# A change to a kernel

A Trainium2 kernel in raw Bass. Each change is traced through the code before it is run; then its result is given, and at the end why.

## The inputs

The reference program's inputs, by name, type and shape:

~~~text
L0_attn_x: float32 [4, 1024, 128]
L0_attn_ln_gamma: float32 [128]
L0_attn_ln_beta: float32 [128]
L0_attn_w_qkv: float32 [128, 384]
L0_attn_b_qkv: float32 [384]
L0_attn_w_out: float32 [128, 128]
L0_attn_b_out: float32 [128]
L0_ffn_Wg_s: float32 [256, 128]
L0_ffn_Wu_s: float32 [256, 128]
L0_ffn_Wd_s: float32 [128, 256]
L0_ffn_Wg: float32 [8, 256, 128]
L0_ffn_Wu: float32 [8, 256, 128]
L0_ffn_Wd: float32 [8, 128, 256]
L0_ffn_Wr: float32 [8, 128]
L0_ffn_rb: float32 [8]
L1_attn_Wq: float32 [2048, 128]
L1_attn_Wk: float32 [2048, 128]
L1_attn_Wv: float32 [2048, 128]
L1_attn_Wo: float32 [128, 2048]
L1_attn_lambda_q1: float32 [8, 128]
L1_attn_lambda_k1: float32 [8, 128]
L1_attn_lambda_q2: float32 [8, 128]
L1_attn_lambda_k2: float32 [8, 128]
L1_attn_rms_scale: float32 [256]
L1_ffn_w_gate: float32 [352, 128]
L1_ffn_w_up: float32 [352, 128]
L1_ffn_w_down: float32 [128, 352]
~~~

## The kernel

This version passes the check below. Parts that the changes do not touch are left out, as marked.

~~~python
import math
from collections import Counter
from contextlib import ExitStack
import concourse.bass as bass
from concourse import mybir
ALU = mybir.AluOpType
ACT = mybir.ActivationFunctionType
AX = mybir.AxisListType.X
F32 = mybir.dt.float32
F32R = mybir.dt.float32r
I32 = mybir.dt.int32
B, T, C = 4, 1024, 128
NT = T // 128
A_EARLY = 124384
SB_END = 229344
SCALE = float(8.0 ** -0.5)
NU = 4 * B
# ... lines 18 to 26 left out
NJ = 4 * B
# ... lines 28 to 32 left out
    def wait_ge(self, name, value):
        if value > self.seen.get(name, 0):
            self.seen[name] = value
            self.e.wait_ge(self.sems[name], value)
class Ring:
    def __init__(self, slots):
        self.slots, self.i = slots, 0
    def take(self):
        self.i += 1
        return self.slots[(self.i - 1) % len(self.slots)]
class Plan:
    def __init__(self):
        self.steps, self.clock, self.due, self.bank = [], 0, {}, {}
        self.user, self.before = {}, {}
    def do(self, *step):
        self.steps.append(step)
    def on(self, banks, *step):
        self.bank[step] = banks[0]
        self.before[step] = list(dict.fromkeys(self.user[k] for k in banks if k in self.user))
        for k in banks:
            self.user[k] = step
        self.steps.append(step)
    def later(self, slots, *step):
        self.due.setdefault(self.clock + slots, []).append(step)
    def tick(self):
        self.clock += 1
        self.steps += self.due.pop(self.clock, ())
class Tally:
    def __init__(self, plan, signals, read):
        self.plan, self.read = plan, read
        self.value, self.by, self.end = {}, {}, Counter()
        self.place, self.rises = {}, {}
        for place, step in enumerate(plan.steps):
            self.place[step] = place
            made = signals[step[0]]
            for name, by in (made(*step[1:]) if callable(made) else made).items():
                if by:
                    self.end[name] += by
                    self.value[name, step], self.by[name, step] = self.end[name], by
                    self.rises.setdefault(name, []).append((place, self.end[name]))
    def at(self, name, *step, i=None):
        return name, self.value[name, step] - (0 if i is None else self.by[name, step] - i)
    def now(self, name, *step):
        rises, first, end = self.rises.get(name, []), 0, len(self.rises.get(name, []))
        while first < end:
            mid = (first + end) // 2
            first, end = (mid + 1, end) if rises[mid][0] < self.place[step] else (first, mid)
        return name, rises[first - 1][1] if first else 0
    def freed(self, *step):
        return [self.at(*t) for before in self.plan.before[step] for t in self.read[before[0]](*before[1:])]
# ... lines 83 to 88 stand in the diff
    "choose": lambda b: [(1 + k // 3, ("choose_step", b, k)) for k in range(15)],
    "c_turn_x": lambda b, c: [(1, ("c_turn_low", b, c))],
    "c_project": lambda v: [(1, ("c_project_low", v))],
    "turn_weights": lambda k: [(1, ("turn_weights_low", k))],
    "d_turn_x": lambda j: [(1, ("d_turn_low", j))],
    "gate": lambda j, i: [(1, ("gate_factor", j, i))],
}
def project_signals(u, w, c):
    out = {"a_qk_pe": 1, "a_tq": 1}
    if u == 0 and (w == 1 or c == 0):
        out |= {"a_first_dve": 3}
    else:
        out |= {"a_th": 2, "a_qs": 1}
    return out
def snapped(on_dve):
    return lambda i: {"d_q": 1} if i < 7 or i == 9 else {"d_qd": 1} if on_dve else {"d_qp": 1}
ON_DVE, ON_POOL = snapped(True), snapped(False)
SIGNALS = {
    "one": {"a_z": 1},
    "first": {"a_first_dve": 45, "a_first_pool": 4, "a_first_act": 6, "a_wh": 1, "a_ws": 1},
    "turn_h": lambda b, c: {"a_hT_pe": 1, "a_hT_act": 2, "a_hh" if b else "a_first_dve": 1},
    "first_hn": {"a_first_dve": 3, "a_first_act": 2},
    "project": project_signals,
    "residual": {"a_xn": 2},
    "values": {"a_v_pe": 1, "a_v_dve": 4},
    "ln_stats": {"ln": 2},
    "ln_gather": lambda who, b, k: {"ln": 5, "ln_rs": 1} if k else {"ln": 4},
    "ln_apply": {"ln_apply": 2},
    "row1": {"a_nm": 1},
    "row2": {"a_mt_pe": 1, "a_mt_act": 2},
    "row2_low": lambda u, c: {"a_mt_dve": 1, f"a_mdma{u % 3}_{c}": 128},
    "maxima": {"a_max_pe": 1, "a_max_dve": 1},
    "scores": {"a_st": 1, "a_exp": 1},
    "sums": lambda u, hs: {"a_pv": 1, "a_oe": 1} if hs % 8 == 7 else {"a_pv": 1},
    "divide": {"a_ot_pe": 1, "a_rc": 1, "a_on": 1},
    "turn_o": {"a_oc_pe": 1, "a_oc_act": 1},
# ... lines 125 to 143 left out
    "scale": {"c_wsc": 2},
# ... lines 145 to 185 left out
READ = {
    "turn_h": lambda *a: [("a_hT_act", "turn_h", *a)],
    "project": lambda *a: [("a_tq", "project", *a)],
    "values": lambda *a: [("a_v_dve", "values", *a)],
    "row2": lambda *a: [("a_mt_act", "row2", *a)],
    "maxima": lambda *a: [("a_max_dve", "maxima", *a)],
    "scores": lambda *a: [("a_exp", "scores", *a)],
    "sums": lambda u, hs: [("a_oe", "sums", u, 15)],
    "divide": lambda *a: [("a_on", "divide", *a)],
    "turn_o": lambda *a: [("a_oc_act", "turn_o", *a)],
    "out_project": lambda *a: [("a_add", "out_project", *a)],
    "m_turn_x": lambda *a: [("b_xl", "m_turn_x", *a)],
    "route": lambda *a: [("b_r", "route", *a)],
    "spread": lambda *a: [("b_cw_act", "spread", *a)],
    "item": lambda n: [("b_sg", "item", n), ("b_hf", "product", n)],
    "down": lambda n: [("b_y", "down", n + 2 * NE - 1)],
    "finish": lambda *a: [("b_add", "finish", *a)],
    "small2": lambda: [("c_lmn", "small2")],
    "fold": lambda h: [("c_wm", "fold", h)],
    "c_turn_x": lambda *a: [("c_xT", "c_turn_x", *a)],
    "c_project": lambda v: [("c_T", "c_project", v)],
    "score": lambda *a: [("c_ex", "exponent", *a)],
    "turn": lambda *a: [("c_dl", "low", *a)],
    "output": lambda n: [("c_yg", "output", n)],
    "pv": lambda p, part: [("c_yl", "pv", p, 3)],
    "turn_weights": lambda k: [("d_wth", "turn_weights", k)],
    "turn_down": lambda: [("d_hT", "turn_down")],
    "d_turn_x": lambda j: [("d_xh", "d_turn_x", j)],
    "gate": lambda *a: [("d_g", "gate_factor", *a)],
    "up": lambda *a: [("d_h", "up", *a)],
    "d_turn_h": lambda *a: [("d_hT", "d_turn_h", *a)],
    "d_down": lambda j: [("d_add", "d_down", j)],
    "l_turn_x": lambda i: [("d_xl", "l_turn_x", i)],
    "l_gate": lambda i: [("d_g", "l_silu", i)],
    "l_up": lambda i: [("d_h", "l_times", i)],
    "l_down": lambda i: [("d_add", "l_down", i)],
# ... lines 222 to 236 stand in the diff
        for slots, s in FOLLOWS.get(step[0], lambda *a: ())(*step[1:]):
            p.later(slots, *s)
    hooks = {}
# ... lines 240 to 253 stand in the diff
    for c in range(2):
        hook(2 + c, 5, "values", 0, c)
    for u in range(NU):
        b, gr = divmod(u, 4)
        s0 = 8 * u
        if gr == 1 and b + 1 < B:
            for i, f in enumerate(norm("x", b + 1) + norm("xn", b + 1)):
                hook(s0, 5 * i + 4 * (i // 10), *f)
            for c in range(2):
                hook(s0 + 15 + c, 3, "turn_h", b + 1, c)
                hook(s0 + 19 + c, 7, "values", b + 1, c)
        if u + 1 < NU:
            for i, (w, c) in enumerate(((1, 0), (1, 1), (0, 0), (0, 1))):
                hook(s0 + 2 + i, 1, "project", u + 1, w, c)
        for c in range(2):
            hook(s0 + 3 + 4 * c, 7, "row1", u, c)
            hook(s0 + 4 + 4 * c, 5, "row2", u, c)
        e0 = s0 + LAG0
        for r in range(2):
            hook(e0 + 5 + 4 * r, 4, "divide", u, r)
            if gr == 3:
                hook(e0 + 6 + 4 * r, 7, "turn_o", b, r)
                hook(e0 + 7 + 4 * r, 5, "out_project", b, r)
    def prepare(b):
        return norm("x1", b) + [("m_turn_x", b, 0), ("m_turn_x", b, 1), ("route", b, 0), ("route", b, 1),
                                ("choose", b), ("spread", b)]
    ahead = [[] for _ in range(64)]
    ahead[0].append(("small_weights",))
    for n in range(NE):
        ahead[5 * n + 2 if n > 2 else n].append(("load", n))
        ahead[16 + 5 * n].append(("split", n))
    for at, step in zip((*range(10, 30, 2), 33, 36, 40, 42, 45, 58), prepare(0)):
        ahead[at].append(step)
    ahead = iter(ahead)
    for s in range(8 * NU + LAG0 + 2):
        for i in range(8):
# ... lines 290 to 300 stand in the diff
                else:
                    p.do("sums", up, m_p)
            for step in hooks.get((s, i), ()):
                put(step)
            if ue == NU - 1:
                for step in next(ahead, ()):
                    put(step)
            p.tick()
# ... lines 309 to 315 stand in the diff
        hooks.setdefault(n, []).append(step)
    for k, step in enumerate(tail):
        hook(2 * k + 1, *step)
    for q in range(2 * B):
        hook(18 * q + 22, "finish", q)
    for b in range(1, B):
        m = 36 * (b - 1)
        for k, step in zip((*range(2, 12), 14, 16, 18, 20, 21, 27), prepare(b)):
            hook(m + k, *step)
        hook(m + 30, "load_cw", b, 0)
        hook(m + 37, "load_cw", b, 1)
    inside = [(16, ("small",)), (19, ("small_exp",)), (24, ("small2",))]
    at = [30, 33, 44, 66, 69, 80, 102, 105]
    for h, n in enumerate(at):
        inside += [(at[h - 2] + 1 if h > 1 else 8 + h, ("c_load", h)), (n - 2, ("scale", h)), (n, ("fold", h))]
    for n, step in zip((*range(110, 120), 132, 134), norm("x2", 0) + [("c_turn_x", 0, 0), ("c_turn_x", 0, 1)]):
        inside.append((n, step))
    inside += [(137, ("c_project", 0)), (138, ("keep_x", 0, None))]
    for n, step in sorted(inside, key=lambda o: o[0]):
        hook(n, *step)
    def experts(n):
        if n < NITEM:
            p.on(pairs.take(), "item", n)
        if 0 < n <= NITEM:
            p.do("halves", n - 1)
        if n < NITEM:
            p.do("product", n)
        if 0 <= n - LAG < NITEM:
            if (n - LAG) % (2 * NE) == 0:
                p.on([6], "down", n - LAG)
            else:
                p.do("down", n - LAG)
        for step in hooks.get(n, ()):
            put(step)
# ... lines 350 to 353 left out
    slots = Ring([(0, 1), (2, 3)])
    ring.slots, ring.i = [4, 5, 7], 0
# ... lines 356 to 370 left out
        for k, step in enumerate(norm("x2", b)):
# ... lines 372 to 382 left out
        at = {NJ - 3: (0, 1, 1.5, 6, 8, 10, 12, 14, 14.5, 19, 20, 22),
              NJ - 2: (-1, 0, 1.5, 5, 6, 6.5, 7, 7.5)}.get(j, (0, 1, 1.5, 6, 8, 10, 12, 14, 14.5, 19, 20, 32))
# ... lines 385 to 389 left out
    for n, step in sorted(out, key=lambda o: o[0]):
        if step[0] in RINGED:
# ... lines 392 to 394 left out
    for n in range(NTAU + 48):
        for s in range(2):
            if 3 <= n < NTAU + 3:
                on_ring("turn", n - 3, s)
            if n < NTAU:
                p.on(slots.take(), "score", n, s)
# ... lines 401 to 407 left out
            for step in early.get(n + s / 2, ()):
                put(step)
            if s and 7 <= n < NTAU + 7:
                on_ring("output", n - 7)
            if 5 <= n < NTAU + 5:
                pair, part = (n - 5) // 2, 2 * ((n - 5) % 2) + s
                if part == 0:
                    p.on([6], "pv", pair, part)
# ... lines 416 to 419 left out
            for step in late.get(n + s / 2, ()):
                put(step)
            p.tick()
    ring.slots = ring.slots + [0, 1, 2, 3]
# ... lines 424 to 427 left out
    for i in range(2):
        on_ring("d_turn_h", NJ - 2, i)
    on_ring("d_down", NJ - 2)
    for i in range(2):
        on_ring("l_turn_x", i)
    for i in range(2):
        on_ring("l_gate", i)
        on_ring("l_up", i)
# ... lines 436 to 442 left out
    for i in range(2):
        on_ring("d_turn_h", NJ - 1, i)
    for i in range(2):
        on_ring("l_down", i)
    return p
def memory(nc, io):
    m = Ctx()
    where, top = {}, 16512
    def put(name, shape, dt, offset):
        t = nc.alloc_sbuf_tensor_at(name, shape, dt, offset=offset)
        where[t.name] = name, shape, offset
        return t
    def sb(name, shape, dt=F32):
        nonlocal top
        t = put(name, shape, dt, top)
        top += (4 * math.prod(shape[1:]) + 31) // 32 * 32
        return t
    def plain(t):
        name, shape, offset = where[t.name]
        return nc.alloc_sbuf_tensor_at(name + "_f", shape, F32, offset=offset)
    m.xres = sb("xres", [128, 4 * NT, 128])
    m.ident_t = sb("ident", [128, 128])
    m.ident = m.ident_t[:, :]
    m.st = sb("ln_st", [128, NT, 6])
    m.mv = sb("ln_mv", [128, NT, 2])
    m.ve = sb("ln_ve", [128, NT])
    m.rs = sb("ln_rs", [128, NT])
    m.mh = sb("ln_mh", [128, NT])
    m.xn = sb("xn", [128, NT, 128])
    free_from = top
    m.Ks, m.Qs = [None] * 3, [None] * 3
    for i in (1, 2):
# ... lines 475 to 481 stand in the diff
    m.wqkh = sb("a_wqkh", [128, 2, 4, 128], F32R)
    m.wqkl = sb("a_wqkl", [128, 2, 4, 128], F32R)
    m.wv = sb("a_wv", [128, 128])
    assert top <= A_EARLY, top
# ... lines 486 to 492 stand in the diff
    m.OT = sb("a_OT", [128, T])
    m.Oa = sb("a_Oa", [128, NT, 128])
    m.Oc = sb("a_Oc", [128, T])
    m.wo = sb("a_wo", [128, 128])
    m.bqk = sb("a_bqk", [128, 2, 4])
    m.msk = sb("a_msk", [128, 2])
    m.gb = sb("a_gb", [128, 2])
    m.bvo = sb("a_bvo", [128, 2, 128])
    m.mx2 = [sb(f"a_mx{i}", [128, 2, 4, 4, 2]) for i in range(2)]
    m.nm0 = [[sb(f"a_nm{i}_{c}", [128, 16]) for c in range(2)] for i in range(2)]
    m.mT = [[sb(f"a_mT{i}_{c}", [16, 2, 128], F32R) for c in range(2)] for i in range(2)]
    m.rc = [sb(f"a_rc{i}", [128, 4, 4]) for i in range(2)]
    m.nb = sb("a_nb", [128, NT])
    assert top <= SB_END, top
    top = free_from
    m.wh = sb("b_wh", [128, NE, 768], F32R)
    m.wl = sb("b_wl", [128, NE, 768], F32R)
    b_stg = top
    m.stg = [sb(f"b_stg{i}", [128, 768]) for i in range(3)]
    top = b_stg + 2 * 5120
    m.xh, m.xl = [None] * 2, [None] * 2
    for i in range(2):
        m.xh[i] = sb(f"b_xh{i}", [128, T], F32R)
        m.xl[i] = sb(f"b_xl{i}", [128, T], F32R)
    m.wr = sb("b_wr", [128, 8])
    m.wrh = sb("b_wrh", [128, 8], F32R)
    m.wrl = sb("b_wrl", [128, 8], F32R)
# ... lines 520 to 556 left out
    m.X = [[sb(f"c_{n}0", [128, T], F32R) for n in ("xth", "xtl")]]
    m.xkh, m.xkl = [sb("c_" + n, [128, T], F32R) for n in ("xkh", "xkl")]
    assert top <= A_EARLY + 16384
    top = free_from
    m.P1 = [[sb(f"c_P0_{i}", [128, T]) for i in range(4)], [sb("c_P1_0", [128, T])]]
    m.X.append([sb(f"c_{n}1", [128, T], F32R) for n in ("xth", "xtl")])
    m.P1[1] += [sb(f"c_P1_{i}", [128, T]) for i in range(1, 4)]
# ... lines 564 to 569 left out
    m.DT = [[sb(f"c_DT{l}_{i}", [128, 8, 256], F32R) for l in range(2)] for i in range(2)]
# ... lines 571 to 601 left out
def a_early_free(v):
    return [v.at("a_st", "scores", 14, 15, 1), v.at("a_qk_pe", "project", 15, 0, 1),
            v.at("a_v_dve", "values", 3, 1), v.at("a_xn", "residual", 3), v.at("a_hT_pe", "turn_h", 3, 1)]
def a_free(v, *step):
    return [v.at("a_oe", "sums", NU - 1, 7), v.at("a_oe", "sums", NU - 1, 15), v.at("a_st", "scores", NU - 1, 15, 1),
            v.now("a_add", *step), v.now("a_rc", *step)]
def scalar_engine(e, w, v, m):
    at, P = v.at, m.P8
    def bank(*step):
        return P[:, v.plan.bank[step], :]
    def normed(dst, src, t):
        e.activation(dst[:, t, :], src[:, t, :], ACT.Identity, bias=m.nb[:, t:t + 1],
                     scale=m.rs[:, t:t + 1]).then_inc(m.S["a_first_act"])
# ... lines 615 to 630 left out
        normed(m.hn, m.xn, 7)
    def turn_h(b, c):
        ps = bank("turn_h", b, c)
        cs = slice(512 * c, 512 * c + 512)
        for dst in (m.hTh[b % 2], m.hT):
            w.wait_ge(*at("a_hT_pe", "turn_h", b, c))
            w.wait_ge("a_w", 112)
            if b:
                w.wait_ge(*at("a_v_dve", "values", b - 1, 1))
            if b > 1:
                w.wait_ge(*at("a_qk_pe", "project", 4 * b - 5, 0, 1))
            if b:
                w.wait_ge(*at("a_hh" if b > 1 else "a_first_dve", "turn_h", b - 1, c))
            e.activation(dst[:, cs], ps, ACT.Identity, bias=m.gb[:, 1:2],
                         scale=m.gb[:, 0:1]).then_inc(m.S["a_hT_act"])
    def project(u, wh, c):
        gr, k = u % 4, projects.index((u, wh, c))
        w.wait_ge(*at("a_qk_pe", "project", u, wh, c))
        if k > 1:
            uu, ww, cc = projects[k - 2]
            w.wait_ge(*at("a_first_dve" if uu == 0 and (ww, cc) != (0, 1) else "a_qs", "project", uu, ww, cc))
        e.activation(m.tq[k % 2][:, :], bank("project", u, wh, c), ACT.Identity,
                     bias=m.bqk[:, wh, gr:gr + 1]).then_inc(m.S["a_tq"])
    projects = [s[1:] for s in v.plan.steps if s[0] == "project"]
    def row2(u, c):
        ps, t = bank("row2", u, c), m.mT[u % 2][c]
        w.wait_ge(*at("a_mt_pe", "row2", u, c))
        if u > 1:
# ... lines 659 to 671 stand in the diff
            w.wait_ge(*at("a_pv", "sums", u, hs))
            if u:
                w.wait_ge(*at("a_ot_pe", "divide", u - 1, c))
            e.activation(m.OT[:, 512 * c:512 * c + 512], P[:, 4, :], ACT.Copy).then_inc(m.S["a_oe"])
    def turn_o(b, r):
        w.wait_ge(*at("a_oc_pe", "turn_o", b, r))
        if b:
            w.wait_ge(*at("a_op_pe", "out_project", b - 1, r))
        e.activation(m.Oc[:, 512 * r:512 * r + 512], bank("turn_o", b, r), ACT.Copy).then_inc(m.S["a_oc_act"])
    def m_turn_x(b, c):
        w.wait_ge(*at("b_xT_pe", "m_turn_x", b, c))
        if b > 1:
            w.wait_ge(*at("b_up", "item", 36 * (b - 2) + 35))
        if b == 0:
            for t in a_early_free(v):
                w.wait_ge(*t)
        e.activation(m.xh[b % 2][:, 512 * c:512 * c + 512], bank("m_turn_x", b, c), ACT.Copy).then_inc(m.S["b_xh"])
    def choose(b):
        w.wait_ge(*at("b_r", "route", b, 1))
        e.activation(m.rt[1][:, :, :], m.rt[0][:, :, :], ACT.Exp, scale=-1.0).then_inc(m.S["b_r_act"])
    def spread(b):
        w.wait_ge(*at("b_cw_pe", "spread", b))
        if b:
            w.wait_ge(*at("b_cwd", "spread", b - 1))
        e.activation(m.cwT[:, :], bank("spread", b)[0:64, 0:128], ACT.Copy).then_inc(m.S["b_cw_act"])
    def item(n):
        w.wait_ge(*at("b_gate", "item", n))
        if n > 2:
# ... lines 700 to 708 left out
    def down(n):
        q, k = divmod(n, 2 * NE)
        if k == 2 * NE - 1:
# ... lines 712 to 714 left out
            e.activation(m.yT[:, :], P[:, 6, :], ACT.Copy).then_inc(m.S["b_y"])
    def small_exp():
        w.wait_ge(*at("c_lam", "small", i=2))
        e.activation(m.le[:, :], m.le[:, :], ACT.Exp).then_inc(m.S["c_lam_act"])
    def small2():
        w.wait_ge(*at("c_lam_pe", "small2"))
        e.activation(m.nlam[:, :], bank("small2")[:, 0:8], ACT.Copy, scale=-1.0).then_inc(m.S["c_lmn"])
    def fold(h):
        ps, a = bank("fold", h), m.cstg[h % 2]
# ... lines 724 to 726 left out
        e.activation(m.mhi[:, h, :], ps[:, 0:256], ACT.Copy, scale=float(128.0 ** -0.5)).then_inc(m.S["c_wma"])
# ... lines 728 to 731 left out
    def c_turn_x(b, c):
        ps, cs = bank("c_turn_x", b, c), slice(512 * c, 512 * c + 512)
# ... lines 734 to 743 left out
    def keep_x(b, part):
# ... lines 745 to 750 left out
        for c in range(2) if part is None else [part]:
            cs = slice(512 * c, 512 * c + 512)
            e.activation(m.xkh[:, cs], xv[:, cs], ACT.Copy).then_inc(m.S["c_xk"])
    def c_project(n):
        ps = bank("c_project", n)
# ... lines 756 to 764 left out
    def exponent(n, s):
        u, t = divmod(n, 8)
        k = v.plan.bank["score", n, s]
# ... lines 768 to 774 left out
        e.activation(m.P1[s][n % 4][:, :], P[:, k:k + 2, :].rearrange("p c k -> p (c k)"), ACT.Exp,
                     bias=m.nm[:, n % 4, s:s + 1],
                     accum_out=m.sm[u % 2][:, s, t:t + 1]).then_inc(m.S["c_ex"])
    def turn(n, half):
        p, o = n // 2, 128 * (n % 2)
        w.wait_ge(*at("c_tr", "turn", n, half))
# ... lines 781 to 784 left out
        e.activation(m.DT[p % 2][0][:, 4 * half:4 * half + 4, o:o + 128],
                     bank("turn", n, half).rearrange("p (t q) -> p t q", t=4), ACT.Copy).then_inc(m.S["c_dh"])
    def pv(p, part):
        if part == 3:
# ... lines 789 to 791 left out
            e.activation(m.Yh[p % 2][:, :], P[:, 6, 0:256], ACT.Copy).then_inc(m.S["c_yh"])
    def output(n):
        u, t = divmod(n, 8)
        ps = bank("output", n)
# ... lines 796 to 819 left out
        ps = bank("d_turn_x", j)
# ... lines 821 to 826 left out
    def tanh(ps, i):
        e.activation(m.h[:, i, :], ps[:, 0:NF], ACT.Tanh, scale=0.5).then_inc(m.S["d_sg"])
# ... lines 829 to 848 left out
    parts = dict(first=first, first_hn=first_hn, turn_h=turn_h, project=project, row2=row2, scores=scores, sums=sums,
                 turn_o=turn_o, m_turn_x=m_turn_x, choose=choose, spread=spread, item=item, halves=halves, down=down,
# ... lines 851 to 854 left out
    for kind, *a in v.plan.steps:
        if kind in parts:
            parts[kind](*a)
def norm_places(v):
    order = list(dict.fromkeys(s[1:3] for s in v.plan.steps if s[0] == "ln_stats"))
# ... lines 860 to 863 left out
def norm_apply(e, w, v, m, who, b, k):
    at = v.at
# ... lines 866 to 874 left out
    elif who == "xn":
        w.wait_ge(*at("a_hT_pe", "turn_h", b - 1, 1))
    elif who == "x1":
# ... lines 878 to 881 left out
    elif b == 0:
        w.wait_ge(*at("b_xT_pe", "m_turn_x", B - 1, 1))
    elif b == 1:
# ... lines 885 to 893 left out
def quant_tiles(m, kind, j):
# ... lines 895 to 898 left out
    elif kind == "xq":
        r, src, i, first, nb = 128, m.fx[:, :, :].rearrange("p i d -> p (i d)"), 0, 0, 16
    elif kind == "hq":
        r, src, i, first, nb = 128, m.h[:, :, :].rearrange("p i d -> p (i d)"), 1, 0, 44
    elif kind == "lxq":
# ... lines 904 to 910 left out
def quant_snap(e, w, v, m, kind, j, i):
    _, _, _, tn, tc, _, _ = quant_tiles(m, kind, j)
# ... lines 913 to 917 left out
def vector_engine(e, w, v, m):
    at, P = v.at, m.P8
    before_norm = norm_places(v)
    def bank(*step):
        return P[:, v.plan.bank[step], :]
    def first_stats(src, h, done):
# ... lines 924 to 928 left out
        c = slice(4 * h, 4 * h + 4)
        w.wait_ge("a_first_dve", done + 8)
        e.tensor_scalar(m.ve[:, c], m.mv[:, c, 1], 1e-5, None, ALU.add).then_inc(m.S["a_first_dve"])
    def first_apply(src, dst, h, power):
        c = slice(4 * h, 4 * h + 4)
# ... lines 934 to 959 left out
    def ln_stats(who, b, k):
        src, _ = norm_tiles(m, who, b)
        if who == "x":
            w.wait_ge(f"x{b}", 16)
        elif who == "xn":
            w.wait_ge(*at("ln_apply", "ln_apply", "x", b, 3))
        elif who == "x1":
# ... lines 967 to 987 left out
    def ln_apply(who, b, k):
        if on_vector(who, b):
            norm_apply(e, w, v, m, who, b, k)
    def turn_h(b, c):
        cs = slice(512 * c, 512 * c + 512)
        if b == 0:
            w.wait_ge(*at("a_hT_act", "turn_h", b, c))
            e.tensor_tensor(m.hTl[0][:, cs], m.hT[:, cs], m.hTh[0][:, cs].bitcast(F32),
                            ALU.subtract).then_inc(m.S["a_first_dve"])
    def values(b, r):
        dst = m.Vp[b % 2][:, 0:NT * 144].rearrange("p (t h d) -> p t h d", t=NT, d=9)[:, 4 * r:4 * r + 4, :, 0:8]
        src = bank("values", b, r).rearrange("p (t h d) -> p t h d", t=4, d=8)
        bv = m.bvo[:, 0, :].rearrange("p (h d) -> p h d", d=8)
        w.wait_ge(*at("a_v_pe", "values", b, r))
        w.wait_ge(*at("a_z", "one", b % 2))
        if b > 1:
            w.wait_ge(*at("a_pv", "sums", 4 * b - 5, 15))
        for i in range(4):
            e.tensor_tensor(dst[:, i], src[:, i], bv, ALU.add).then_inc(m.S["a_v_dve"])
    def project(u, wh, c):
        if (u, wh) != (0, 1) and (u, c) != (0, 0):
            return
        q, cs, s = projects.index((u, wh, c)) % 2, slice(512 * c, 512 * c + 512), m.S["a_first_dve"]
        w.wait_ge(*at("a_tq", "project", u, wh, c))
        e.tensor_scalar(m.th[q][:, :].bitcast(F32R), m.tq[q][:, :], 1.0, 0.0, ALU.mult, ALU.add).then_inc(s)
        w.wait_ge(*at("a_first_dve", "project", u, wh, c, i=1))
        e.tensor_scalar(m.th[q][:, :], m.th[q][:, :], m.msk[:, wh:wh + 1], 0.0, ALU.mult, ALU.add).then_inc(s)
# ... lines 1015 to 1026 stand in the diff
        if u > 1:
            w.wait_ge(*at("a_mt_pe", "row2", u - 2, c))
        e.tensor_reduce(m.nm0[u % 2][c][:, :], m.mx2[u % 2][:, c].rearrange("p j t h -> p (j t) h"), AX, ALU.max,
                        negate=True).then_inc(m.S["a_nm"])
    def row2_low(u, c):
        t = m.mT[u % 2][c]
        w.wait_ge(*at("a_mt_act", "row2", u, c))
        e.tensor_tensor(t[:, 1, :], t[:, 1, :].bitcast(F32), t[:, 0, :].bitcast(F32),
                        ALU.subtract).then_inc(m.S["a_mt_dve"])
    def divide(u, r):
        b, gr = divmod(u, 4)
        vw = bank("divide", u, r).rearrange("p (t j d) -> p t j d", t=4, j=4)
        w.wait_ge(*at("a_ot_pe", "divide", u, r))
        e.reciprocal(m.rc[r][:, :, :], vw[:, :, :, 8]).then_inc(m.S["a_rc"])
        w.wait_ge(*at("a_rc", "divide", u, r))
        if b:
            w.wait_ge(*at("a_oc_pe", "turn_o", b - 1, r))
        e.tensor_tensor(m.Oa[:, 4 * r:4 * r + 4, 32 * gr:32 * gr + 32].rearrange("p t (j d) -> p t j d", j=4),
                        vw[:, :, :, 0:8], m.rc[r][:, :, :].unsqueeze(3).to_broadcast([128, 4, 4, 8]),
                        ALU.mult).then_inc(m.S["a_on"])
    def out_project(b, r):
        xs = m.xres[:, 8 * b + 4 * r:8 * b + 4 * r + 4, :].rearrange("p t c -> p (t c)")
        w.wait_ge(*at("a_op_pe", "out_project", b, r))
        w.wait_ge(*at("a_xn", "residual", b))
        e.tensor_tensor(xs, bank("out_project", b, r), xs, ALU.add).then_inc(m.S["a_add"])
    def small_weights():
        w.wait_ge("b_w", 48)
        for t in a_early_free(v):
# ... lines 1055 to 1064 left out
    def m_turn_x(b, c):
        cs = slice(512 * c, 512 * c + 512)
# ... lines 1067 to 1075 left out
    def choose_step(b, k):
# ... lines 1077 to 1083 left out
        elif k == 1:
            e.reciprocal(R[1], R[1]).then_inc(s)
        elif k in (2, 8):
            e.tensor_reduce(M[0], R[1] if k == 2 else R[3], AX, ALU.max).then_inc(s)
        elif k in (3, 9):
            e.tensor_tensor(R[2] if k == 3 else R[4], R[1] if k == 3 else R[3], wide[0], ALU.is_equal).then_inc(s)
        elif k in (4, 10):
            one = R[2] if k == 4 else R[4]
            e.tensor_tensor(one, one, W8, ALU.mult).then_inc(s)
        elif k in (5, 11):
            e.tensor_reduce(M[1], R[2] if k == 5 else R[4], AX, ALU.max).then_inc(s)
        elif k in (6, 12):
            e.tensor_tensor(R[2] if k == 6 else R[4], W8, wide[1], ALU.is_equal).then_inc(s)
        elif k == 7:
            e.scalar_tensor_tensor(out=R[3], in0=R[2], scalar=-2.0, in1=R[1], op0=ALU.mult, op1=ALU.add).then_inc(s)
        elif k == 13:
# ... lines 1100 to 1104 left out
    def product(n):
# ... lines 1106 to 1115 left out
        e.tensor_tensor(m.hf[n % 3][:, :], m.sg[n % 3][:, :], P[:, v.plan.bank["item", n] + 1, :],
# ... lines 1117 to 1142 left out
    def scale(h):
# ... lines 1144 to 1149 left out
        ps, a = bank("fold", h), m.cstg[h % 2]
# ... lines 1151 to 1160 left out
    def c_turn_low(b, c):
        cs = slice(512 * c, 512 * c + 512)
# ... lines 1163 to 1165 left out
    def keep_x(b, part):
        xv = m.xn[:, :, :].rearrange("p t d -> p (t d)")
        for k, c in enumerate(range(2) if part is None else [part]):
            cs = slice(512 * c, 512 * c + 512)
# ... lines 1170 to 1172 left out
    def score(n, s):
        k = v.plan.bank["score", n, s]
# ... lines 1175 to 1177 left out
        e.tensor_reduce(m.nm[:, n % 4, s:s + 1], P[:, k:k + 2, :].rearrange("p c k -> p (c k)"), AX, ALU.max,
                        negate=True).then_inc(m.S["c_nm"])
    def combine(n):
# ... lines 1181 to 1190 left out
        if n == NTAU - 1:
            p0, p1 = [m.P1[s][n % 4][:, 0:T // 2] for s in range(2)]
# ... lines 1193 to 1196 left out
    def low(n, half):
        p, o = n // 2, 128 * (n % 2)
        hi, lo = [m.DT[p % 2][l][:, 4 * half:4 * half + 4, o:o + 128] for l in range(2)]
        w.wait_ge(*at("c_dh", "turn", n, half))
        e.tensor_tensor(lo, bank("turn", n, half).rearrange("p (t q) -> p t q", t=4), hi.bitcast(F32),
                        ALU.subtract).then_inc(m.S["c_dl"])
    def pv(p, part):
        if part == 3:
# ... lines 1205 to 1207 left out
            e.tensor_tensor(m.Yl[p % 2][:, :], P[:, 6, 0:256], m.Yh[p % 2][:, :].bitcast(F32),
                            ALU.subtract).then_inc(m.S["c_yl"])
    def factor(u, first, end):
        r = slice(first, end)
# ... lines 1212 to 1235 left out
    def quant(kind, j, i):
# ... lines 1237 to 1242 left out
        if i == 0:
# ... lines 1244 to 1248 left out
            elif kind == "xq":
                w.wait_ge(*at("d_ln", "norm2", j))
            elif kind == "hq":
                w.wait_ge(*at("d_h", "up", j, 1))
            elif kind == "lxq":
# ... lines 1254 to 1265 left out
        elif i == 2:
            e.reciprocal(mx, sc).then_inc(s)
        elif i == 3:
            e.tensor_scalar(mx, mx, 1.0 - 2.0 ** -23, None, ALU.mult).then_inc(s)
        elif i == 4:
            e.tensor_tensor(blk(tn), blk(src), wide(mx), ALU.mult).then_inc(s)
        elif i == 5:
            e.tensor_scalar(tc.bitcast(I32), tn.bitcast(I32), 0x7F800000, None, ALU.bitwise_and).then_inc(s)
        elif i == 6:
# ... lines 1275 to 1324 left out
    def l_norm():
        j, s, two = NJ - 1, m.S["d_ln"], range(2)
        for i in two:
            w.wait_ge(*at("c_add", "add", 2 * j + 1, 3, i=1 + i))
            e.bn_stats(m.fst[:, i, :], m.xres[:, 2 * j + i, :]).then_inc(s)
        for i in two:
# ... lines 1331 to 1333 left out
        for i in two:
            w.wait_ge(*at("d_ln", "l_norm", i=3 + i))
            e.tensor_scalar(m.fvr[:, 0, i:i + 1], m.fmv[:, i, 1:2], 1e-5, None, ALU.add).then_inc(s)
        for i in two:
# ... lines 1338 to 1356 left out
    parts = dict(first=first, first_hn=first_hn, ln_stats=ln_stats, ln_gather=ln_gather, ln_apply=ln_apply,
                 turn_h=turn_h, values=values, project=project, maxima=maxima, row1=row1, row2_low=row2_low,
                 divide=divide, out_project=out_project, small_weights=small_weights, split=split, m_turn_x=m_turn_x,
                 route=route, choose_step=choose_step, product=product, halves=halves, finish=finish, small=small,
                 small_exp=small_exp, scale=scale, fold=fold, c_turn_low=c_turn_low, keep_x=keep_x, score=score,
# ... lines 1362 to 1365 left out
    for kind, *a in v.plan.steps:
        if kind in ("wq", "xq", "hq", "lxq", "lhq"):
            quant(kind, *a)
        elif kind in parts:
            parts[kind](*a)
def tensor_engine(e, w, v, m):
    at, P, ident = v.at, m.P8, m.ident
    def bank(*step):
        for t in v.freed(*step):
            w.wait_ge(*t)
        return P[:, v.plan.bank[step], :]
    def turn_h(b, c):
        ps = bank("turn_h", b, c)
        if b:
            w.wait_ge(*at("ln_apply", "ln_apply", "xn", b, 3))
        else:
            w.wait_ge("a_first_act", 8 if c else 6)
            w.wait_ge("a_first_dve", 49 if c else 36)
        for i in range(4):
            tt = e.transpose(ps[:, 128 * i:128 * i + 128], m.hn[:, 4 * c + i, :], ident)
        tt.then_inc(m.S["a_hT_pe"])
    def values(b, r):
        ps = bank("values", b, r)
        w.wait_ge(*at("a_hT_act", "turn_h", b, 1))
        w.wait_ge("a_w", 112)
        for i in range(4):
            tt = e.matmul(ps[:, 128 * i:128 * i + 128], m.hT[:, (4 * r + i) * 128:(4 * r + i + 1) * 128], m.wv[:, :],
                          start=True, stop=True)
        tt.then_inc(m.S["a_v_pe"])
    def project(u, wh, c):
        b, gr = divmod(u, 4)
        ps = bank("project", u, wh, c)
        cs = slice(512 * c, 512 * c + 512)
        w.wait_ge(*at("a_ws", "first"))
        w.wait_ge(*at("a_hh" if b else "a_first_dve", "turn_h", b, c))
# ... lines 1401 to 1446 stand in the diff
        ps = bank("divide", u, r)
        w.wait_ge(*at("a_oe", "sums", u, 15 if r else 7))
        for i in range(4):
            tt = e.transpose(ps[:, 128 * i:128 * i + 128], m.OT[:, (4 * r + i) * 128:(4 * r + i + 1) * 128], ident)
        tt.then_inc(m.S["a_ot_pe"])
    def turn_o(b, r):
        ps = bank("turn_o", b, r)
        w.wait_ge(*at("a_on", "divide", 4 * b + 3, r))
        for i in range(4):
            tt = e.transpose(ps[:, 128 * i:128 * i + 128], m.Oa[:, 4 * r + i, :], ident)
        tt.then_inc(m.S["a_oc_pe"])
    def out_project(b, r):
        ps = bank("out_project", b, r)
        w.wait_ge(*at("a_oc_act", "turn_o", b, r))
        w.wait_ge("a_w", 112)
        for i in range(4):
            tt = e.matmul(ps[:, 128 * i:128 * i + 128], m.Oc[:, (4 * r + i) * 128:(4 * r + i + 1) * 128], m.wo[:, :],
                          start=True, stop=True)
        tt.then_inc(m.S["a_op_pe"])
    def m_turn_x(b, c):
        ps = bank("m_turn_x", b, c)
        w.wait_ge(*at("ln_apply", "ln_apply", "x1", b, 3))
        for i in range(4):
            tt = e.transpose(ps[:, 128 * i:128 * i + 128], m.xn[:, 4 * c + i, :], ident)
        tt.then_inc(m.S["b_xT_pe"])
    def route(b, c):
        ps = bank("route", b, c)
        w.wait_ge(*at("b_xl", "m_turn_x", b, c))
        w.wait_ge(*at("b_wsplit", "small_weights"))
        for i in range(4):
            cs = slice(512 * c + 128 * i, 512 * c + 128 * i + 128)
# ... lines 1478 to 1481 left out
        ps = bank("spread", b)
        w.wait_ge(*at("b_r", "choose_step", b, 14))
        e.transpose(ps[0:64, 0:128], m.rt[5][:, :, :].rearrange("p t x -> p (t x)"), ident).then_inc(m.S["b_cw_pe"])
    def item(n):
        q, k = divmod(n, 2 * NE)
        b, c, x, i = q // 2, q % 2, k // 2, k % 2
        cs = slice(512 * c, 512 * c + 512)
        bank("item", n)
        first = v.plan.bank["item", n]
        w.wait_ge(*at("b_xl", "m_turn_x", b, c))
        w.wait_ge(*at("b_wsplit", "split", x))
        for half, ps, s in ((0, P[:, first, :], "b_gate"), (256, P[:, first + 1, :], "b_up")):
            col = half + 128 * i
# ... lines 1495 to 1497 left out
    def down(n):
# ... lines 1499 to 1504 left out
        for j, (a, h) in enumerate(((m.wh, m.hh), (m.wl, m.hh), (m.wh, m.hl))):
            tt = e.matmul(P[:, 6, :], a[:, x, col:col + 128], h[n % 4][:, :], start=(k == 0 and j == 0),
# ... lines 1507 to 1509 left out
        ps = bank("finish", q)
# ... lines 1511 to 1515 left out
        ps = bank("small2")
        w.wait_ge(*at("c_lam", "small_exp"))
        e.matmul(ps[:, 0:8], m.lam[:, 1, :], m.dg[:, :], start=True, stop=True).then_inc(m.S["c_lam_pe"])
    def fold(h):
        ps, a = bank("fold", h), m.cstg[h % 2]
# ... lines 1521 to 1523 left out
        w.wait_ge(*at("c_wsc", "scale", h))
# ... lines 1525 to 1528 left out
        ps = bank("c_turn_x", b, c)
# ... lines 1530 to 1533 left out
    def c_project(n):
        b, p, h = n // 32, n // 8 % 4, n % 8
        xth, xtl = m.X[b % 2]
        ps = bank("c_project", n)
        cs = slice(256 * p, 256 * p + 256)
# ... lines 1539 to 1545 left out
    def score(n, s):
# ... lines 1547 to 1550 left out
        k = v.plan.bank["score", n, s]
        ps = P[:, k:k + 2, :]
        qs = slice(128 * (n % 2), 128 * (n % 2) + 128)
# ... lines 1554 to 1560 left out
    def turn(n, half):
        ps = bank("turn", n, half)
        if n == NTAU - 1:
            w.wait_ge(*at("c_D" if half else "c_Dd", "combine", n))
        else:
            w.wait_ge(*at("c_D", "combine", n))
        for i in range(4):
            kt = 4 * half + i
            tt = e.transpose(ps[:, 128 * i:128 * i + 128], m.P1[0][n % 4][:, 128 * kt:128 * kt + 128], ident)
        tt.then_inc(m.S["c_tr"])
    def pv(p, part):
        b, half = p // 32, part // 2
        w.wait_ge(*at("c_dl", "low", 2 * p + 1, half))
        w.wait_ge(*at("c_dl", "low", 2 * p, 1))
        if b:
            w.wait_ge(*at("c_xTl", "keep_x", b, half))
        else:
            w.wait_ge(*at("c_xTl", "keep_x", 0, None, i=1 + half))
        if part == 0:
            bank("pv", p, 0)
        for i in range(2):
            kt = 2 * part + i
            for j, (x, l) in enumerate(((m.xkh, 0), (m.xkl, 0), (m.xkh, 1))):
                tt = e.matmul(P[:, 6, 0:256], x[:, 128 * kt:128 * kt + 128], m.DT[p % 2][l][:, kt, :],
                              start=(kt == 0 and j == 0), stop=(kt, j) == (7, 2))
        if part == 3:
            tt.then_inc(m.S["c_pv"])
    def output(n):
        h, p, qs = n // 2 % 8, n // 2, slice(128 * (n % 2), 128 * (n % 2) + 128)
        w.wait_ge(*at("c_yl", "pv", p, 3))
        ps = bank("output", n)
# ... lines 1592 to 1596 left out
        ps = bank("turn_weights", t)
# ... lines 1598 to 1607 left out
        ps = bank("turn_down")
# ... lines 1609 to 1611 left out
        ps = bank("d_turn_x", j)
# ... lines 1613 to 1622 left out
        ps = bank("gate", j, i)
# ... lines 1624 to 1628 left out
        ps = bank("d_turn_h", j, i)
# ... lines 1630 to 1640 left out
        ps = bank("d_down", j)
# ... lines 1642 to 1647 left out
        ps = bank("l_turn_x", i)
# ... lines 1649 to 1651 left out
        ps = bank("l_gate", i)
# ... lines 1653 to 1657 left out
        ps = bank("l_down", i)
        w.wait_ge(*at("d_hT", "d_turn_h", NJ - 1, i))
        down_rows(ps[:, 0:128], i).then_inc(m.S["d_dn"])
    parts = dict(turn_h=turn_h, values=values, project=project, maxima=maxima, row2=row2, scores=scores, sums=sums,
                 divide=divide, turn_o=turn_o, out_project=out_project, m_turn_x=m_turn_x, route=route, spread=spread,
# ... lines 1663 to 1667 left out
    for kind, *a in v.plan.steps:
        if kind in parts:
            parts[kind](*a)
def gpsimd_engine(e, w, v, m):
    at = v.at
    before_norm = norm_places(v)
    def one(i):
        w.wait_ge(*v.now("a_qs", "one", i))
        e.memset(m.Vp[i][:, :], 1.0).then_inc(m.S["a_z"])
    def first():
        for h, done in ((0, 9), (1, 18), (0, 30), (1, 45)):
            c = slice(4 * h, 4 * h + 4)
# ... lines 1680 to 1709 left out
    def turn_h(b, c):
        cs = slice(512 * c, 512 * c + 512)
        if b:
            w.wait_ge(*at("a_hT_act", "turn_h", b, c))
            if b > 1:
                w.wait_ge(*at("a_qk_pe", "project", 4 * b - 5, 0, 1))
            e.tensor_tensor(m.hTl[b % 2][:, cs], m.hT[:, cs], m.hTh[b % 2][:, cs].bitcast(F32),
                            ALU.subtract).then_inc(m.S["a_hh"])
    projects = [s[1:] for s in v.plan.steps if s[0] == "project"]
    def project(u, wh, c):
        q, cs = projects.index((u, wh, c)) % 2, slice(512 * c, 512 * c + 512)
        if u or (wh, c) == (0, 1):
            w.wait_ge(*at("a_tq", "project", u, wh, c))
            e.tensor_scalar(m.th[q][:, :].bitcast(F32R), m.tq[q][:, :], 1.0, 0.0, ALU.mult,
                            ALU.add).then_inc(m.S["a_th"])
            w.wait_ge(*at("a_th", "project", u, wh, c, i=1))
            e.tensor_scalar(m.th[q][:, :], m.th[q][:, :], m.msk[:, wh:wh + 1], 0.0, ALU.mult,
                            ALU.add).then_inc(m.S["a_th"])
            w.wait_ge(*at("a_th", "project", u, wh, c))
            if u > 2:
                w.wait_ge(*at("a_st", "scores", u - 3, 15, 1))
            dst = m.Ks[u % 3] if wh else m.Qs[u % 3]
            e.tensor_tensor(dst[:, cs], m.th[q][:, :], m.tq[q][:, :], ALU.add).then_inc(m.S["a_qs"])
    def item(n):
        q, k = divmod(n, 2 * NE)
        b, c, x = q // 2, q % 2, k // 2
        if x:
            w.wait_ge(*at("b_sg", "item", n))
            part = 0 if x == 1 else 1 if x < 4 else 2
            w.wait_ge(*at(f"b_cwb{c}_{part}", "load_cw", b, c))
# ... lines 1740 to 1745 left out
    def combine(n):
        p0, p1 = [m.P1[s][n % 4][:, T // 2 if n == NTAU - 1 else 0:T] for s in range(2)]
# ... lines 1748 to 1751 left out
    def factor(u, first, end):
        F, r = m.ff[u % 2], slice(first, end)
# ... lines 1754 to 1767 left out
    parts = dict(one=one, first=first, ln_gather=ln_gather, ln_apply=ln_apply, residual=residual,
                 turn_h=turn_h, project=project, item=item, c_project_low=c_project_low, combine=combine,
                 factor=factor, norm1=norm1, l_norm=l_norm)
    for kind, *a in v.plan.steps:
# ... lines 1772 to 1774 left out
        elif kind in parts:
            parts[kind](*a)
def sync_engine(e, w, v, m, io, out):
    at, S = v.at, m.S
# ... lines 1779 to 1781 left out
    def row2_low(u, c):
        w.wait_ge(*at("a_mt_dve", "row2_low", u, c))
        w.wait_ge(*v.now("a_max_pe", "row2_low", u, c))
        for j in range(4):
            for r in range(2):
                row = 32 * j + 24 + r
                e.dma_start(m.Qs[u % 3][row:row + 1, 512 * c:512 * c + 512].bitcast(F32).rearrange(
                    "p (t q) -> p t q", t=4), m.mT[u % 2][c][4 * j:4 * j + 4, r, :].bitcast(F32)).then_inc(
                        S[f"a_mdma{u % 3}_{c}"], 16)
# ... lines 1791 to 1804 left out
    def load_cw(b, c):
# ... lines 1806 to 1808 left out
        elif c:
            for t in a_free(v, "load_cw", 0, 1):
                w.wait_ge(*t)
        else:
            w.wait_ge(*at("a_st", "scores", NU - 1, 15, 1))
        for part, (first, end) in enumerate(((0, 1), (1, 3), (3, 8))):
            for x in range(first, end):
                e.dma_start(m.cwB[c][:, x, :], m.cwd[b, c, x].rearrange("t q -> (t q)").unsqueeze(0).to_broadcast(
                    [128, 512])).then_inc(S[f"b_cwb{c}_{part}"], 16)
# ... lines 1818 to 1860 left out
    for kind, *a in v.plan.steps:
# ... lines 1862 to 1864 left out
def build(nc, io, out):
    with ExitStack() as ctx:
        v = Tally(plan_all(), SIGNALS, READ)
        m = memory(nc, io)
        m.P8 = ctx.enter_context(nc.psum_tensor("P", [128, 8, 512], F32))
        names = ["id", "mh", "a_w", "b_w", *[f"x{b}" for b in range(B + 1)], *v.end]
        m.S = {n: ctx.enter_context(nc.semaphore(n)) for n in dict.fromkeys(names)}
# ... lines 1872 to 1877 left out
def layouts(inputs):
# ... lines 1879 to 1905 left out
    for wg, wu, wd in [(a["L0_ffn_Wg_s"], a["L0_ffn_Wu_s"], a["L0_ffn_Wd_s"])] + [
            (a["L0_ffn_Wg"][e], a["L0_ffn_Wu"][e], a["L0_ffn_Wd"][e]) for e in range(8)]:
        moe.append(np.concatenate([wg.T, wu.T, wd.T[0:128], wd.T[128:256]], 1))
    h["moe"] = np.stack(moe)
    h["wr"] = a["L0_ffn_Wr"].T
# ... lines 1911 to 1914 left out
    wo = r("Wo").T.reshape(8, 2, 128, 128).transpose(0, 2, 1, 3)
# ... lines 1916 to 1918 left out
    h["rsc"] = r("rms_scale").reshape(2, 128).T
# ... lines 1920 to 1937 left out
~~~

## The check

Each version is built for the chip and then run in the instruction-level simulator with its race detector on. The run must end, and the outputs must be finite and agree with the reference within bounds. A version can fail by a data race, a semaphore race, a deadlock, NaN or inf, wrong values, a read of memory that it has not written, or a refusal by the build. The simulator fills memory that was never written with NaN and refuses most reads of bytes that still belong to an earlier tile. The race detector takes semaphore waits and drains, with what follows from them, as order. Queue order serves between TensorE's matmuls and transposes, except in the row-tile case below; on another engine it does not order a compute instruction's write after an earlier compute instruction's read, whatever the distance. It also counts as data races, when nothing orders them, two engines on one PSUM bank and 32-partition quadrant, reads included; two matmuls from different row tiles of one tiling mode into one bank and quadrant; and two Pool instructions in which different Q7 cores both read or both write the same 16 partitions, the cores being counted from each operand's start partition. A wait on an engine's compute instruction covers its earlier compute instructions. Most reads of SBUF or PSUM bytes last written under another tensor's name are refused, padding included.

## Change 1, to the kernel above

~~~diff
--- before.py
+++ after.py
@@ -83,6 +83,7 @@
 RINGED = {"turn_h", "project", "values", "row2", "divide", "turn_o", "out_project", "m_turn_x", "route", "spread",
           "finish", "small2", "fold", "c_turn_x", "c_project", "turn_weights", "turn_down", "d_turn_x", "gate", "up",
           "d_turn_h", "d_down"}
+RINGED_ACT = {"turn_h", "project", "row2", "turn_o"}
 FOLLOWS = {
     "row2": lambda u, c: [(2, ("row2_low", u, c))],
     "ln_apply": lambda who, b, k: [(8, ("residual", b))] if (who, k) == ("x", 3) else [],
@@ -222,15 +223,17 @@
 }
 def plan_all():
     p = Plan()
-    ring = Ring([7, 0, 2, 5])
-    twos = Ring([(0, 1), (2, 3), (5, 6)])
+    ring = Ring([0, 1, 2, 3])
+    act_ring = Ring([5, 6, 7])
     def on_ring(*step):
         p.on([ring.take()], *step)
     def norm(who, b):
         return ([("ln_stats", who, b, k) for k in range(4)] + [("ln_gather", who, b, k) for k in range(2)] +
                 [("ln_apply", who, b, k) for k in range(4)])
     def put(step):
-        if step[0] in RINGED:
+        if step[0] in RINGED_ACT:
+            p.on([act_ring.take()], *step)
+        elif step[0] in RINGED:
             on_ring(*step)
         else:
             p.do(*step)
@@ -240,14 +243,13 @@
     def hook(s, slot, *step):
         hooks.setdefault((s + slot // 8, slot % 8), []).append(step)
     p.do("first")
-    on_ring("turn_h", 0, 0)
+    put(("turn_h", 0, 0))
     p.do("first_hn")
     for i in range(2):
         hook(i, 2, "one", i)
-    on_ring("project", 0, 1, 0)
-    on_ring("project", 0, 0, 0)
-    on_ring("turn_h", 0, 1)
-    ring.slots = [7]
+    put(("project", 0, 1, 0))
+    put(("project", 0, 0, 0))
+    put(("turn_h", 0, 1))
     hook(0, 4, "project", 0, 1, 1)
     hook(1, 2, "project", 0, 0, 1)
     p.later(8, "residual", 0)
@@ -290,11 +292,11 @@
             um, m = divmod(2 * s + i // 4, 16)
             ue, m_e = divmod(2 * (s - LAG0) + i // 4, 16)
             up, m_p = divmod(2 * (s - LAG0 - 1) + i // 4, 16)
-            if i % 2 == 0 and um < NU:
+            if um < NU:
                 t, half = (m % 4, m // 4) if um == 0 and m < 8 else (m // 2, m % 2)
-                p.on(twos.take(), "maxima", um, t, half, i // 2 % 2)
-            if i % 2 and 0 <= ue < NU:
-                p.on(twos.take(), "scores", ue, m_e, i // 2 % 2)
+                on_ring("maxima", um, t, i % 4, half)
+            if 0 <= ue < NU:
+                p.on([act_ring.take()], "scores", ue, m_e, (i + 2) % 4)
             if i % 4 == 1 and 0 <= up < NU:
                 if m_p == 0:
                     p.on([4], "sums", up, m_p)
@@ -309,7 +311,7 @@
     tail = [step for k in sorted(hooks) if k[0] > s for step in hooks[k]]
     p.do("load_cw", 0, 0)
     p.do("load_cw", 0, 1)
-    ring.slots, ring.i = [7], 0
+    ring.slots, ring.i, act_ring = [7], 0, ring
     pairs = Ring([(0, 1), (2, 3), (4, 5)])
     hooks = {}
     def hook(n, *step):
@@ -475,7 +477,6 @@
         m.Ks[i] = sb(f"a_Ks{i}", [128, T], F32R)
         m.Qs[i] = sb(f"a_Qs{i}", [128, T], F32R)
     m.hT = sb("a_hT", [128, T])
-    m.hTh = [sb(f"a_hTh{i}", [128, T], F32R) for i in range(2)]
     m.hTl = [sb(f"a_hTl{i}", [128, T], F32R) for i in range(2)]
     m.hn = sb("a_hn", [128, NT, 128])
     m.wqk = sb("a_wqk", [128, 2, 4, 128])
@@ -486,7 +487,8 @@
     top = A_EARLY
     m.Ks[0] = sb("a_Ks0", [128, T], F32R)
     m.Qs[0] = sb("a_Qs0", [128, T], F32R)
-    m.PT = [[sb(f"a_PT{j}_{i}", [128, 2, 512]) for i in range(4)] for j in range(2)]
+    m.hTh = [sb(f"a_hTh{i}", [128, T], F32R) for i in range(2)]
+    m.PT = [[sb(f"a_PT{j}_{i}", [128, 512]) for i in range(4)] for j in range(4)]
     m.Vp = [sb(f"a_Vp{i}", [128, NT * 144 + 32]) for i in range(2)]
     m.tq = [sb(f"a_tq{i}", [128, 512]) for i in range(2)]
     m.th = [sb(f"a_th{i}", [128, 512]) for i in range(2)]
@@ -659,13 +661,11 @@
             w.wait_ge(*at(f"a_mdma{(u - 2) % 3}_{c}", "row2_low", u - 2, c))
         e.activation(t[:, 0, :], ps[0:16, 0:128], ACT.Copy).then_inc(m.S["a_mt_act"])
         e.activation(t[:, 1, :].bitcast(F32), ps[0:16, 0:128], ACT.Copy).then_inc(m.S["a_mt_act"])
-    def scores(u, hs, two):
-        k = v.plan.bank["scores", u, hs, two]
-        w.wait_ge(*at("a_st", "scores", u, hs, two))
+    def scores(u, hs, j):
+        w.wait_ge(*at("a_st", "scores", u, hs, j))
         if 16 * u + hs > 3:
             w.wait_ge(*at("a_pv", "sums", *divmod(16 * u + hs - 4, 16)))
-        e.activation(m.PT[two][hs % 4][:, :, :].rearrange("p j q -> p (j q)"),
-                     P[:, k:k + 2, :].rearrange("p j q -> p (j q)"), ACT.Exp, scale=SCALE).then_inc(m.S["a_exp"])
+        e.activation(m.PT[j][hs % 4][:, :], bank("scores", u, hs, j), ACT.Exp, scale=SCALE).then_inc(m.S["a_exp"])
     def sums(u, hs):
         c, kt = divmod(hs, 8)
         if kt == 7:
@@ -1015,12 +1015,11 @@
         w.wait_ge(*at("a_first_dve", "project", u, wh, c, i=2))
         e.tensor_tensor((m.Ks if wh else m.Qs)[0][:, cs], m.th[q][:, :], m.tq[q][:, :], ALU.add).then_inc(s)
     projects = [s[1:] for s in v.plan.steps if s[0] == "project"]
-    def maxima(u, t, half, two):
-        k = v.plan.bank["maxima", u, t, half, two]
-        w.wait_ge(*at("a_max_pe", "maxima", u, t, half, two))
+    def maxima(u, t, j, half):
+        w.wait_ge(*at("a_max_pe", "maxima", u, t, j, half))
         if u > 1:
             w.wait_ge(*at("a_nm", "row1", u - 2, t // 4))
-        e.tensor_reduce(m.mx2[u % 2][:, t // 4, 2 * two:2 * two + 2, t % 4, half], P[:, k:k + 2, :],
+        e.tensor_reduce(m.mx2[u % 2][:, t // 4, j, t % 4, half:half + 1], bank("maxima", u, t, j, half),
                         AX, ALU.max).then_inc(m.S["a_max_dve"])
     def row1(u, c):
         w.wait_ge(*v.now("a_max_dve", "row1", u, c))
@@ -1401,46 +1400,38 @@
         for i, (a, h) in enumerate(((m.wqkh, m.hTh), (m.wqkh, m.hTl), (m.wqkl, m.hTh))):
             tt = e.matmul(ps, a[:, wh, gr, :], h[b % 2][:, cs], start=(i == 0), stop=(i == 2))
         tt.then_inc(m.S["a_qk_pe"])
-    def maxima(u, t, half, two):
-        bank("maxima", u, t, half, two)
-        k = v.plan.bank["maxima", u, t, half, two]
+    def maxima(u, t, j, half):
+        ps, r = bank("maxima", u, t, j, half), slice(32 * j, 32 * j + 32)
         if u == 0:
             w.wait_ge(*at("a_first_dve", "project", 0, 1, half))
         else:
             w.wait_ge(*at("a_qs", "project", u, 1, half))
         w.wait_ge(*at("a_first_dve" if u == 0 and t < 4 else "a_qs", "project", u, 0, t // 4))
-        for j in (2 * two, 2 * two + 1):
-            r = slice(32 * j, 32 * j + 32)
-            tt = e.matmul(P[:, k + j % 2, :], m.Qs[u % 3][r, 128 * t:128 * t + 128],
-                          m.Ks[u % 3][r, 512 * half:512 * half + 512], start=True, stop=True)
-        tt.then_inc(m.S["a_max_pe"])
+        e.matmul(ps, m.Qs[u % 3][r, 128 * t:128 * t + 128], m.Ks[u % 3][r, 512 * half:512 * half + 512],
+                 start=True, stop=True).then_inc(m.S["a_max_pe"])
     def row2(u, c):
         ps = bank("row2", u, c)
         w.wait_ge(*at("a_nm", "row1", u, c))
         e.transpose(ps[0:16, 0:128], m.nm0[u % 2][c][:, :], ident).then_inc(m.S["a_mt_pe"])
-    def scores(u, hs, two):
+    def scores(u, hs, j):
         c, kt = divmod(hs, 8)
-        bank("scores", u, hs, two)
-        k = v.plan.bank["scores", u, hs, two]
+        ps, r = bank("scores", u, hs, j), slice(32 * j, 32 * j + 32)
         w.wait_ge(*at(f"a_mdma{u % 3}_{c}", "row2_low", u, c))
-        for j in (2 * two, 2 * two + 1):
-            r = slice(32 * j, 32 * j + 32)
-            tt = e.matmul(P[:, k + j % 2, :], m.Ks[u % 3][r, 128 * kt:128 * kt + 128],
-                          m.Qs[u % 3][r, 512 * c:512 * c + 512], start=True, stop=True)
-        tt.then_inc(m.S["a_st"])
+        e.matmul(ps, m.Ks[u % 3][r, 128 * kt:128 * kt + 128], m.Qs[u % 3][r, 512 * c:512 * c + 512],
+                 start=True, stop=True).then_inc(m.S["a_st"])
     def sums(u, hs):
         b, gr = divmod(u, 4)
         c, kt = divmod(hs, 8)
         O = P[:, 4, :]
         for j in range(4):
             at_v = 144 * kt + 9 * (4 * gr + j)
-            w.wait_ge(*at("a_exp", "scores", u, hs, j // 2))
+            w.wait_ge(*at("a_exp", "scores", u, hs, j))
             w.wait_ge(*at("a_v_dve", "values", b, 1))
             if c:
                 w.wait_ge(*at("a_oe", "sums", u, 7))
             elif u:
                 w.wait_ge(*at("a_oe", "sums", u - 1, 15))
-            tt = e.matmul(O[32 * j:32 * j + 32, :], m.Vp[b % 2][:, at_v:at_v + 32], m.PT[j // 2][hs % 4][:, j % 2, :],
+            tt = e.matmul(O[32 * j:32 * j + 32, :], m.Vp[b % 2][:, at_v:at_v + 32], m.PT[j][hs % 4][:, :],
                           start=(kt == 0), stop=(kt == 7))
         tt.then_inc(m.S["a_pv"])
     def divide(u, r):
~~~

### Trace

1. Hunks in order.
 - `RINGED_ACT` names turn_h, project, row2, turn_o.
 - `ring` becomes banks 0-3, `twos` goes, `act_ring` is 5, 6, 7; `put` routes to it.
 - Opening steps go through `put`; `ring.slots = [7]` goes.
 - Maxima and scores become one step per head j, one bank each, at every i. Scores use j = (i+2)%4.
 - After phase a: `act_ring` becomes `ring`.
 - `hTh` moves from the early region to after `Qs[0]`; `PT` becomes 4×4 tiles [128, 512].
 - ACT `scores`, DVE `maxima`, PE `maxima`, `scores`, `sums` follow (`a_st`, `a_exp`, `a_max_pe`, `a_max_dve`).

2. Step names. Maxima: the plan issues `("maxima", um, t, i % 4, half)` and both engines take `(u, t, j, half)`. m = 2s + i//4 is constant over four i, so each (t, half) gets j = 0..3 once. For u=0: s=0 gives t=0,1 half 0; m=7 (s=3) gives t=3 half 1; m=15 gives t=7 half 1. All 64 steps per unit are distinct, so `bank[step]` is never overwritten. Scores: 16 hs × 4 j, also distinct.

3. Stale indices: `v.at("a_st", "scores", 14, 15, 1)`, `("scores", NU - 1, 15, 1)` and Pool's `("scores", u - 3, 15, 1)` used to name the second and last half. Does 1 now stop short of j=2,3, leaving Ks/Qs reads open? For hs=15, i = 4,5,6,7 gives j = 2,3,0,1. Thus j=1 is issued last and its `a_st` value is the highest. A PE wait covers earlier PE instructions, and the Trainium skill's TensorE page has matmuls completing in program order. The rotated order closes it.

4. `sums` waits `a_exp` for j=0..3 in turn. Values ascend in the order 2,3,0,1, so j=1's is the highest, and once it is met, j=2, j=3 are already met by a higher seen value. ACT issues the exps in the same plan order, so a count identifies its exp.

5. PT reuse: exp of (hs, j) writes `PT[j][hs % 4]` after `a_pv` of hs-4, incremented on the last of the four matmuls of that sums step. Sums hs-4 is planned one s earlier than scores hs (hs=4 at s=LAG0+2; sums 0 at LAG0+1, i=1). No forward wait.

6. PSUM banks, opening. turn_h(0,0) takes 5, project 6 and 7, turn_h(0,1) takes 5 again: `freed` gives `a_hT_act` of turn_h(0,0), whose value counts both activations. project(0,1,1) takes 6 after `a_tq`. Maxima (0,0,j,0) take 0-3; the next four wait `a_max_dve` of the same banks.

7. Middle trip, u=5. Values, divide and out_project join ring 0-3, so a bank's j can change; row tiles 32j into one bank and quadrant would collide if unordered. `for t in v.freed(*step)` waits for the previous user's final reader before each write: `a_max_dve`, `a_v_dve`, `a_on`, `a_add`. For 5-7: `a_exp`, `a_tq`, `a_mt_act`, `a_hT_act`, `a_oc_act`. Bank 4 belongs to sums alone, guarded by `a_oe`. No bank sees two engines without a wait between.

8. Last trip. The `ahead` steps m_turn_x, route and spread take 0-3 while scores of unit 15 run on 5-7. Then `ring.slots, ring.i, act_ring = [7], 0, ring` rebinds a local of `plan_all`, which `put` sees through its closure, so the tail's turn_o goes to bank 7. Items on (0,1), (2,3), (4,5) and `down` on [6] gather every last user from `p.user`; bank 4 gives `a_oe` of sums(15,15). Closed by `on`.

9. Cycles. Scores on PE wait for an exp three or fewer ring turns back; that exp waits for `a_st` of its own matmul and an older sums. ACT project waits an older `a_qs`; Pool's wait is on scores of u-3. Unit u is projected from s = 8(u-1)+2; scores u-3 end at 8(u-3)+LAG0+7. LAG0's value is not printed, but this wait targets the same plan position as before (i=7 of the same s), so the change adds no new forward edge.

10. Shapes. `bank("scores", ...)` is [128, 512] and so is `PT[j][hs % 4][:, :]`. The reduction writes `mx2[..., j, t % 4, half:half + 1]`, [128, 1], from [128, 512] over X. `row1` rearranges "p j t h", matching. One fp32 bank per matmul output is legal. K=32 at partition 32j is the previous operand.

11. `row1` uses `v.now("a_max_dve", ...)`. It is hooked at s0+3, i=7, after that i's maxima (m=7, j=3), so all 32 maxima of c=0 are counted; likewise s0+7 for c=1. `row2_low` waits `now` of `a_max_pe`, later still, before the DMAs replace rows 24 and 25 of Qs. Both ranges are complete.

12. SBUF space. Early region: 91616 before, 83424 after, limit 124384. Late: 16384 for Ks0, Qs0, hTh; PT 16×2048 = 32768, as before; the rest brings it to about 210144, limit 229344. Fits with room.

13. Later users of the moved bytes. `load_cw`'s branch for b=0, c=0 waits only `a_st` of scores (15, 15, 1). If cwB[0] (16384 bytes) begins at A_EARLY, the bytes below it would formerly be Ks0, Qs0 and two PT tiles; they are now Ks0, Qs0 and both hTh. cwB's offset is left out. For hTh, PE readers are older than that score; Pool's readers precede the PE projects through `a_hh`, and DVE's through `a_first_dve`. ACT's writes precede those. So that single wait covers all accesses to the new occupants.

14. PT's new end and the shifted tail (Vp to nb, up 8192 bytes, ending 210144 instead of 201952) could meet a b-phase buffer written before phase a ends. `a_free` names sums, scores, out_project and divide; which b buffers lie over the shifted tiles and their waits are in left-out lines, so no fault can be shown. Early tiles after hT shift down but stay inside the region guarded by `a_early_free`: hn by `a_hT_pe`, weights and hTl by `a_qk_pe`, wv by `a_v_dve`.

15. Removed waits: the old two-head steps carried one wait per pair; each head now carries the same set (`freed`, `a_mdma`, project waits), so none is lost. Counts reach 16·16·4 = 1024 on `a_exp` and `a_max_pe`; the Trainium skill does not say a ceiling.

16. Weighing. The riskiest new access is the reuse of Ks/Qs and early bytes behind a wait naming j=1; `(i + 2) % 4`, issuing j=1 last, closes it. The remaining doubt is unseen b-phase placement over the shifted late tiles. The forecast is a pass.

Verdict before the run: it passes the check (chance of passing: 83 in 100).

### Result

The version passed the check. It also gave the right result on a Trainium2 chip.

## Why change 1 passed

A near version failed with a data race:

~~~text
RaceCondition: Single-core race (core 0)
WRITE(b_cwB0_140) without proper synchronization with prior op READ(a_PT0_2_75) which is PE instruction #3566, but this WRITE is only synchronized with PE instructions through #3565. The current op is SDMA packets on HWDGE queue of SP (qSPDynamicHW) engines 0,1,2,3,4,5,6,7,8,9,10,11,12,13,14,15 (#295 on engine 0).
Prior Instruction I-26919 :  PE Matmult out=[dt.float32@P_set+2048:[[4096, 32], [1, 512]]] in=[dt.float32@a_PT0_2_75_set:[[512, 128], [1, 512]], dt.float32@a_Vp1_90_set+972:[[1184, 128], [1, 32]]] start_tensor_calc=False stop_tensor_calc=False tile_size=(128, 32) tile_position=(0, 0) 
[cut]
~~~

From that version to this one:

~~~diff
--- before.py
+++ after.py
@@ -478,5 +478,4 @@
         m.Qs[i] = sb(f"a_Qs{i}", [128, T], F32R)
     m.hT = sb("a_hT", [128, T])
-    m.hTh = [sb(f"a_hTh{i}", [128, T], F32R) for i in range(2)]
     m.hTl = [sb(f"a_hTl{i}", [128, T], F32R) for i in range(2)]
     m.hn = sb("a_hn", [128, NT, 128])
@@ -489,4 +488,5 @@
     m.Ks[0] = sb("a_Ks0", [128, T], F32R)
     m.Qs[0] = sb("a_Qs0", [128, T], F32R)
+    m.hTh = [sb(f"a_hTh{i}", [128, T], F32R) for i in range(2)]
     m.PT = [[sb(f"a_PT{j}_{i}", [128, 512]) for i in range(4)] for j in range(4)]
     m.Vp = [sb(f"a_Vp{i}", [128, NT * 144 + 32]) for i in range(2)]
~~~

The tightest place is `load_cw(0, 0)`. Its branch for `c` = 0 waits only on `at("a_st", "scores", NU - 1, 15, 1)`. The plan puts that score at i = 7 of its s; sums 13 of unit 15 stands before it at i = 5, and sums 14 comes only at i = 1 of the next s.

The near version's message shows the consequence. PE #3566 reads `a_PT0_2_75` with `a_Vp1_90_set+972`. That is hs 14, j 0 of unit 15: 144·6 + 9·12 = 972, and 14 % 4 = 2. The DMA into `b_cwB0_140` was ordered only through #3565, likely the score waited on.

Without `hTh` after `Qs[0]`, the four 2048-byte tiles `PT[0][0]` to `PT[0][3]` follow `Qs[0]` directly, and cwB[0] reached the third. The moved `m.hTh = [sb(f"a_hTh{i}", ...)` line puts 8192 bytes there. cwB[0] holds 8·512 floats, 16384 bytes; its offset is not printed, but starting at `A_EARLY` it would end exactly after `hTh[1]`.

The `hTh` bytes are finished early. PE `project` reads them before that score, and waits on `a_hh` or `a_first_dve`, which cover the Pool and DVE readers.

The rule is the checker's, as the section on the check states it: a wait on an engine's compute instruction covers its earlier compute instructions. Nothing there extends it to a later one, and the message counts the wait only through #3565.

The trace in hindsight. The forecast was right. Step 13 decided it: it put both `hTh` tiles where PT tiles had been under cwB[0], and showed their readers older than the one score that `load_cw` waits for. It rested on cwB's left-out offset, and it did not observe that sums 14 and 15 come after that score, which is why `PT[0][2]` and `PT[0][3]` could not lie there; the two PT tiles there before the change were last read by sums 12 and 13, which precede it. Step 16 ranked the `j=1` index as the riskiest access, though the near run points at the PT placement. Step 14's open doubt, b-phase buffers over the shifted late tiles, is settled by the simulator pass for the checker only; the chip run gave the right result. Step 9's unprinted `LAG0` hid no deadlock.

To carry over. When tiles are resized or moved inside memory that a later phase reuses, recompute which old tile lies under each new buffer, and check that the new writer's wait covers that tile's last reader, not merely a neighbouring step.
